# A change to a kernel

A Trainium2 kernel in raw Bass for eight cores. Each change is traced through the code before it is run; then its result is given, and at the end why.

## The inputs

The reference program's inputs, by name, type and shape, before any split over the cores:

~~~text
x: float32 [64, 64, 256]
ctx_2048: float32 [64, 64, 256]
L0_xattn_ln_w: float32 [256]
L0_xattn_ln_b: float32 [256]
L0_xattn_wq: float32 [2048, 256]
L0_xattn_wq_scale: float32 []
L0_xattn_q_in_scale: float32 [256]
L0_xattn_wqx: float32 [2048, 256]
L0_xattn_wqx_scale: float32 []
L0_xattn_qx_in_scale: float32 [256]
L0_xattn_wk: float32 [1024, 256]
L0_xattn_wk_scale: float32 []
L0_xattn_k_in_scale: float32 [256]
L0_xattn_wv: float32 [1024, 256]
L0_xattn_wv_scale: float32 []
L0_xattn_v_in_scale: float32 [256]
L0_xattn_w_kv_x: float32 [2048, 256]
L0_xattn_qln_w: float32 [128]
L0_xattn_qln_b: float32 [128]
L0_xattn_kln_w: float32 [128]
L0_xattn_kln_b: float32 [128]
L0_xattn_qxln_w: float32 [128]
L0_xattn_qxln_b: float32 [128]
L0_xattn_kxln_w: float32 [128]
L0_xattn_kxln_b: float32 [128]
L0_xattn_wproj: float32 [256, 4096]
L0_xattn_proj_w_scale: float32 []
L0_xattn_proj_in_scale: float32 []
L0_xattn_proj_smooth: float32 [4096]
L0_ffn_gate_w: float32 [8, 256]
L0_ffn_w1: float32 [8, 256, 176]
L0_ffn_w3: float32 [8, 256, 176]
L0_ffn_w2: float32 [8, 176, 256]
L0_ffn_sw1: float32 [256, 352]
L0_ffn_sw3: float32 [256, 352]
L0_ffn_sw2: float32 [352, 256]
~~~

## The kernel

This version passes the check below. Parts that the changes do not touch are left out, as marked.

~~~python
from contextlib import ExitStack
import concourse.bass as bass
from concourse import mybir
F32 = mybir.dt.float32
F16 = mybir.dt.float16
BF16 = mybir.dt.bfloat16
U16 = mybir.dt.uint16
ALU = mybir.AluOpType
ACT = mybir.ActivationFunctionType
AX = mybir.AxisListType
P = 128
H = 256
KC = H // P
NH, G = 16, 8
E, I, SI = 8, 176, 352
NE = E + SI // I
FI = NE * I
NU = -(-FI // 256)
NB = -(-FI // 512)
BLK = 512
CORES = 8
TILES = 32 // CORES
QUADS = 4 * TILES
EPS = 1e-5
FP8_MAX = 448.0
SCALE = float(P) ** -0.5
FP8_MIN_NORMAL = 2.0 ** -6
ROUND3 = 24.0
V_IN, V_LNW, V_LNB = 0, 8, 10
V_QLN, V_KLN, V_QXLN, V_KXLN = 12, 14, 16, 18
V_SMOOTH, V_WS, V_PW, V_PI = 20, 52, 56, 57
NV = 58
TQ, TK, TV, TX = range(4)
ATTN_COLS = 6144
QKV_AT = {TQ: 0, TK: 2048, TV: 3072, TX: 4096}
UP_AT = {(0, "mid"): (0,), (1, "early"): (1,), (1, "mid"): (2,), (1, "late"): (3,), (2, "early"): (4,), (2, "mid"): (5,),
         (3, "early"): (6,)}
DOWN_AT = {(1, "early"): (0,), (1, "mid"): (1,), (1, "late"): (2,), (2, "early"): (3,), (2, "mid"): (4,), (3, "early"): (5,),
           (3, "end"): (6,)}
UP_AT_DRAIN = {(0, "mid"): (0,), (0, "late"): (1,), (1, "fill"): (2,), (1, "mid"): (3,), (1, "late"): (4,), (2, "early"): (5,), (2, "late"): (6,)}
GATE_AT_DRAIN = {(0, "mid"): (0,), (1, "early"): (1,), (1, "mid"): (2,), (1, "late"): (3,), (2, "early"): (4,), (3, "early"): (5, 6)}
TANH_AT_DRAIN = {(0, "mid"): (0,), (1, "early"): (1,), (1, "mid"): (2,), (1, "late"): (3,), (2, "early"): (4,), (2, "mid"): (5,), (3, "early"): (6,)}
DOWN_AT_DRAIN = {(1, "late"): (0,), (2, "early"): (1,), (2, "late"): (2, 3), (3, "end"): (4, 5)}
UP_AT_LAST = {(0, "early"): (0, 1), (0, "mid"): (2,), (0, "late"): (3,), (1, "early"): (4,), (1, "mid"): (5,), (1, "late"): (6,)}
TANH_AT_LAST = UP_AT_LAST
GATE_AT_LAST = {(0, "early"): (0,), (0, "mid"): (1, 2), (0, "late"): (3,), (1, "early"): (4,), (1, "mid"): (5,), (1, "late"): (6,)}
DOWN_AT_LAST = {(1, "early"): (0, 1), (1, "mid"): (2,), (1, "late"): (3,), (2, "late"): (4,), (3, "end"): (5, 6)}
DEPTH = 4
def back(t, j, d):
    return t + (j - d) // 4, (j - d) % 4
def bass_xattn_moe(nc, x, cond, wqT, wkT, wvT, wqxT, wkvT, wprojT, w1T, w3T, w2, gateT, vecs, in_rows, out):
    es = ExitStack()
    with es:
        def sb(name, shape, dt=F32):
            return es.enter_context(nc.sbuf_tensor(name, shape, dt))
        def sem(name):
            return es.enter_context(nc.semaphore(name))
        w_attn = sb("w_attn", [P, KC, ATTN_COLS], F16)
        w_kv = sb("w_kv", [P, KC, 2048])
        w_proj = sb("w_proj", [P, 32, H], BF16)
        w_up = sb("w_up", [P, 2, KC, 256 * NU])
        w_down = sb("w_down", [P, 2 * NU, H])
        w_gate = sb("w_gate", [P, KC, E])
        vec = sb("vec", [P, NV])
        ident = sb("ident", [P, P])
        ident16 = sb("ident16", [P, P], BF16)
        expert_rows = sb("expert_rows", [P, 2 * NU * P], BF16)
        tri = sb("tri", [P, E, E])
        minus_half = sb("minus_half", [P, 12])
# ... lines 70 to 106 left out
        ex = sb("ex", [P, 8, 64])
        rsum = sb("rsum", [P, 8])
        rinv = sb("rinv", [P, 8])
        probs = sb("probs", [P, 4, P])
        pT = sb("pT", [P, 4, 2, P])
        cat = sb("cat", [P, 8, P], BF16)
        catm = sb("catm", [P, 8, P], BF16)
        catq = sb("catq", [P, 8, P], BF16)
        x1 = sb("x1", [P, H])
        x1keep = sb("x1keep", [P, H])
        f_stat = sb("f_stat", [P, 6])
        f_mv = sb("f_mv", [P, 2])
        f_r = sb("f_r", [P, 1])
        xn = sb("xn", [P, H])
        xnT = sb("xnT", [P, 2, KC, P])
        g_col = sb("g_col", [P, 8])
        g_sh = sb("g_sh", [P, E])
        g_ex = sb("g_ex", [P, E])
        g_sc = sb("g_sc", [P, E])
        g_gt = sb("g_gt", [P, E, E])
        g_eq = sb("g_eq", [P, E, E])
        g_rank = sb("g_rank", [P, E])
        g_sel = sb("g_sel", [P, E])
        comb = sb("comb", [P, E])
        rest = sb("rest", [P, E])
        comb3 = sb("comb3", [P, 4, 32], BF16)
        combT = sb("combT", [P, P], BF16)
        combs = sb("combs", [P, 2 * NU, P])
        th = sb("th", [P, DEPTH, 2, P])
        gu = sb("gu", [P, DEPTH, 2, P])
        act_ff = sb("act_ff", [P, DEPTH, 2, P])
        yout = sb("yout", [P, H])
        bank = [es.enter_context(nc.psum_tensor(f"bank{i}", [P, 512], F32)) for i in range(8)]
        P_BANK, T_BANK, S_BANK, V_BANK, H_BANK, Y_BANK = (0, 1), (2, 3), 4, 5, 6, 7
        s_vec, s_wd, s_wg = sem("vec_in"), sem("wdown_in"), sem("wgate_in")
        s_attn = [sem(f"wattn_in{j}") for j in range(4)]
        s_wkv = [sem(f"wkv_in{j}") for j in range(2)]
        s_wp = [sem(f"wproj_in{j}") for j in range(4)]
        s_up = sem("wup_in")
        s_rows = sem("scale_rows_in")
        const_step = sem("const_step")
        tab_step = sem("tab_step")
        pad_zeroed = sem("pad_zeroed")
        apart = sem("apart")
        x_in, c_in, r_in, out_sent = sem("x_in"), sem("cond_in"), sem("res_in"), sem("out_sent")
        z_transposed, c_transposed = sem("z_transposed"), sem("cond_transposed")
        proj_done, qk_transposed, scores_done = sem("proj_done"), sem("qk_transposed"), sem("scores_done")
        p_transposed, pv_done, o_done = sem("p_transposed"), sem("pv_done"), sem("o_done")
        xn_transposed, gate_done, comb_transposed = sem("xn_transposed"), sem("gate_done"), sem("comb_transposed")
        spread_done, up_done, down_done = sem("spread_done"), sem("up_done"), sem("down_done")
        zT_ready, condT_ready, raw_ready, v_ready = sem("zT_ready"), sem("condT_ready"), sem("raw_ready"), sem("v_ready")
        qkT_ready, exp_done, pT_ready, cat_scaled = sem("qkT_ready"), sem("exp_done"), sem("pT_ready"), sem("cat_scaled")
        xnT_ready, gexp_done, combT_ready = sem("xnT_ready"), sem("gate_exp_done"), sem("combT_ready")
        combs_ready, tanh_done = sem("combs_ready"), sem("tanh_done")
        first_in = sem("first_in")
        ln1_step, xqkv_step, xx_step = sem("ln1_step"), sem("xqkv_step"), sem("xx_step")
        stats_done, soft_step, quant_step = sem("stats_done"), sem("soft_step"), sem("quant_step")
        xhat_ready, xhat_act, xhat_pool = sem("xhat_ready"), sem("xhat_act"), sem("xhat_pool")
        o_added, ln2_step, gate_step = sem("o_added"), sem("ln2_step"), sem("gate_step")
        gated, out_ready, comb3_ready = sem("gated"), sem("out_ready"), sem("comb3_ready")
        ln1_pow, ln2_pow, rstd_step, p_ready = sem("ln1_pow"), sem("ln2_pow"), sem("rstd_step"), sem("p_ready")
        x1_kept, act_ready = sem("x1_kept"), sem("act_ready")
        def by(per, t, k):
            return max(0, min(per * t + k, per * TILES))
        def has(t, j=0):
            return 0 <= 4 * t + j < QUADS
        def ffn(t):
            return 0 <= t < TILES
        def in_drain(f):
            return f >= TILES - 2
        def last_tile(f):
            return f == TILES - 1
        def ups(f, j, place):
            if not ffn(f):
                return ()
            return (UP_AT_LAST if last_tile(f) else UP_AT_DRAIN if in_drain(f) else UP_AT).get((j, place), ())
        def gates(f, j, place):
            if not ffn(f):
                return ()
            return (GATE_AT_LAST if last_tile(f) else GATE_AT_DRAIN if in_drain(f) else UP_AT).get((j, place), ())
        def tanhs(f, j, place):
            if not ffn(f):
                return ()
            return (TANH_AT_LAST if last_tile(f) else TANH_AT_DRAIN if in_drain(f) else UP_AT).get((j, place), ())
        def earlier(u):
            return u + DEPTH * ((NU - 1 - u) // DEPTH)
        def downs(f, j, place):
            if not ffn(f):
                return ()
            return (DOWN_AT_LAST if last_tile(f) else DOWN_AT_DRAIN if in_drain(f) else DOWN_AT).get((j, place), ())
        def values_bank(t, half):
            return bank[Y_BANK if half and t < 2 else V_BANK]
        def logits(f):
            return bank[S_BANK][:, 0:E] if last_tile(f) else bank[H_BANK][:, 256:256 + E]
        def up_bank(f, u):
            banks = (V_BANK, P_BANK[1], P_BANK[0], H_BANK) if last_tile(f) else (H_BANK, *P_BANK) if in_drain(f) else (H_BANK,)
            return bank[banks[u % len(banks)]]
        def run(eng, step):
            for j in (0, 1, 2, 3):
                step(-1, j)
            for t in range(TILES + 2):
                for j in range(4):
                    step(t, j)
        def spread_to(f, q, a, b):
            where = (T_BANK[0], S_BANK, T_BANK[1], T_BANK[0]) if last_tile(f) else (T_BANK[0], Y_BANK, T_BANK[0], T_BANK[0])
            return bank[where[q]][:, P * a:P * b]
        block = es.enter_context(nc.Block())
        @block.sync
        def _(sp):
            sp.dma_start(xin[:, :], x[0:P, :]).then_inc(x_in, 16)
            sp.dma_start(scale_rows[:, :, :], in_rows.rearrange("p (a n) -> p a n", a=4)).then_inc(s_rows, 16)
            sp.dma_start(vec[:, :], vecs).then_inc(s_vec, 16)
            def load_kv(h):
                for c0 in (512 * h, 1024 + 512 * h):
                    sp.dma_start(w_kv[:, :, c0:c0 + BLK], wkvT[:, c0:c0 + BLK].rearrange("(c p) n -> p c n", p=P))\
                      .then_inc(s_wkv[h], 16)
            sp.dma_start(cin[:, :], cond[0:P, :]).then_inc(c_in, 16)
            sp.dma_start(xres[:, :], x[0:P, :]).then_inc(r_in, 16)
            def next_input(t):
                sp.wait_ge(ln1_step, by(6, t, 3))
                sp.dma_start(xin[:, :], x[bass.ts(t + 1, P), :]).then_inc(x_in, 16)
            def condition(t):
                sp.wait_ge(c_transposed, by(1, t - 1, 1))
                sp.dma_start(cin[:, :], cond[bass.ts(t, P), :]).then_inc(c_in, 16)
            def residual(t):
                sp.wait_ge(o_added, by(4, t - 1, 4))
                sp.dma_start(xres[:, :], x[bass.ts(t, P), :]).then_inc(r_in, 16)
            def tile_loads(t):
                if t < TILES:
                    condition(t)
                if t < TILES - 1:
                    next_input(t)
                if t < TILES:
                    residual(t)
                sp.wait_ge(out_ready, by(1, t - 2, 1))
                sp.dma_start(out[bass.ts(t - 2, P), :], yout[:, :]).then_inc(out_sent, 16)
            next_input(0)
            sp.wait_ge(s_attn[0], 48)
            sp.wait_ge(s_attn[1], 48)
            load_kv(0)
            load_kv(1)
            condition(1)
            sp.dma_start(w_gate[:, :, :], gateT.rearrange("(c p) n -> p c n", p=P)).then_inc(s_wg, 16)
            for w, src in enumerate((w1T, w3T)):
                sp.dma_start(w_up[:, w, :, 0:FI], src.rearrange("(c p) n -> p c n", p=P)).then_inc(s_up, 16)
            next_input(1)
            full = FI // P
            sp.dma_start(w_down[:, 0:full, :], w2[0:full * P, :].rearrange("(c p) n -> p c n", p=P)).then_inc(s_wd, 16)
            sp.dma_start(w_down[0:FI - full * P, full, :], w2[full * P:FI, :]).then_inc(s_wd, 16)
            residual(1)
            for t in range(2, TILES + 2):
                tile_loads(t)
            sp.wait_ge(out_sent, 16 * TILES)
        @block.gpsimd
        def _(pool):
            done = [0]
            def made(instruction):
                instruction.then_inc(const_step, 1)
                done[0] += 1
                pool.wait_ge(const_step, done[0])
            def load_attn(j, ty, src, c0, n):
                at = QKV_AT[ty] + c0
                pool.dma_start(w_attn[:, :, at:at + n], src[:, c0:c0 + n].rearrange("(c p) n -> p c n", p=P))\
                    .then_inc(s_attn[j], 16)
            def load_self(h):
                load_attn(h, TQ, wqT, 1024 * h, 1024)
                load_attn(h, TK, wkT, 512 * h, 512)
                load_attn(h, TV, wvT, 512 * h, 512)
            def load_proj(j):
                pool.dma_start(w_proj[:, 8 * j:8 * j + 8, :], wprojT[1024 * j:1024 * j + 1024, :]
                               .rearrange("(c p) n -> p c n", p=P)).then_inc(s_wp[j], 16)
            made(pool.memset(minus_half[:, :], -0.5))
            load_attn(0, TK, wkT, 0, 512)
            load_attn(0, TQ, wqT, 0, 1024)
            def identity(m):
                made(pool.memset(m[:, :], 0.0))
                made(pool.affine_select(out=m[:, :], in_=m[:, :], compare_op=ALU.not_equal, fill=1.0, base=0,
                                        pattern=[[-1, P]], channel_multiplier=1))
            identity(ident)
            load_attn(0, TV, wvT, 0, 512)
            def expert_band(q):
                rows = expert_rows[32 * q:32 * q + 32, :]
                made(pool.affine_select(out=rows, in_=rows, compare_op=ALU.is_ge, fill=0.0, base=0,
                                        pattern=[[1, 2 * NU * P]], channel_multiplier=-I))
                made(pool.affine_select(out=rows, in_=rows, compare_op=ALU.is_ge, fill=0.0, base=I - 1,
                                        pattern=[[-1, 2 * NU * P]], channel_multiplier=I))
            def setup_later(t, j):
                if (t, j) == (-1, 0):
                    made(pool.memset(eps_head[:, :, :], P * EPS))
                if (t, j) == (-1, 1):
                    load_self(1)
                if (t, j) == (-1, 2):
                    load_attn(2, TX, wqxT, 0, 1024)
                    load_attn(3, TX, wqxT, 1024, 1024)
                if (t, j) == (0, 0):
                    made(pool.memset(pT[:, :, :, :], 0.0))
                if (t, j) == (0, 1):
                    load_proj(0)
                    load_proj(1)
                if (t, j) == (0, 2):
                    load_proj(2)
                    load_proj(3)
                if (t, j) == (0, 3):
                    made(pool.memset(expert_rows[:, :], 1.0))
                    expert_band(0)
                if (t, j) == (1, 0):
                    pool.wait_ge(ln1_pow, by(4, t + 1, 2))
                    identity(ident16)
                    expert_band(1)
                if (t, j) == (1, 1):
                    pool.wait_ge(ln1_pow, by(4, t + 1, 4))
                    expert_band(2)
                if (t, j) == (1, 2):
                    made(pool.memset(tri[:, :, :], 1.0))
                    pool.wait_ge(p_ready, by(4, t, j))
                    made(pool.affine_select(out=tri[:, :, :], in_=tri[:, :, :], compare_op=ALU.is_ge, fill=0.0, base=-1,
                                            pattern=[[1, E], [-1, E]], channel_multiplier=0))
                    made(pool.memset(comb3[:, :, :], 0.0))
                    made(pool.memset(comb3[:, 0, E:NE], 0.5))
            def power(s, dst, src, per, t, k):
                pool.tensor_scalar(dst, src, 1.0, EPS, ALU.mult, ALU.add).then_inc(s, 1)
                pool.wait_ge(s, by(per, t, k + 1))
                pool.tensor_tensor(dst, dst, minus_half[:, 0:1], ALU.pow).then_inc(s, 1)
            def step(t, j):
                def weigh(place):
                    f = t - 2
                    for u in gates(f, j, place):
                        pool.wait_ge(gated, by(14, f, 2 * u + 2))
                        pool.wait_ge(combs_ready, by(NB, f, u // 2 + 1))
                        if u >= DEPTH:
                            pool.wait_ge(down_done, by(NU, f, u - DEPTH + 1))
                        else:
                            pool.wait_ge(down_done, by(NU, f - 1, earlier(u) + 1))
                        pool.tensor_tensor(act_ff[:, u % DEPTH, :, :], gu[:, u % DEPTH, :, :], combs[:, 2 * u:2 * u + 2, :],
                                           ALU.mult).then_inc(act_ready, 1)
                if ffn(t - 1) and j == 3:
                    pool.wait_ge(ln2_step, by(3, t - 1, 2))
                    pool.sem_inc(apart, 1)
                    power(ln2_pow, f_r[:, :], f_mv[:, 1:2], 2, t - 1, 0)
                if j > 0:
                    weigh("early")
                if has(t, j):
                    b = j % 2
                    me, mo = stats[:, b, :, 1], stats[:, b, :, 4]
                    pool.wait_ge(stats_done, by(4, t, j + 1))
                    t2, j2 = back(t, j, 2)
                    pool.wait_ge(xhat_ready, by(4, t2, j2 + 1))
                    pool.wait_ge(xhat_act, by(4, t2, j2 + 1))
                    k = 11 * j
                    pool.tensor_tensor(st_a[:, :], stats[:, b, :, 2], stats[:, b, :, 5], ALU.add).then_inc(rstd_step, 1)
                    pool.tensor_tensor(st_b[:, :], me, mo, ALU.subtract).then_inc(rstd_step, 1)
                    pool.tensor_tensor(minus_mean[:, b, :], me, mo, ALU.add).then_inc(rstd_step, 1)
                    pool.wait_ge(rstd_step, by(44, t, k + 1))
                    pool.tensor_tensor(st_a[:, :], st_a[:, :], eps_head[:, j, :], ALU.add).then_inc(rstd_step, 1)
                    pool.wait_ge(rstd_step, by(44, t, k + 2))
                    pool.tensor_tensor(st_b[:, :], st_b[:, :], st_b[:, :], ALU.mult).then_inc(rstd_step, 1)
# ... lines 363 to 391 left out
                if has(t + 1) and j == 0:
                    pool.wait_ge(ln1_step, by(6, t + 1, 2))
                    pool.sem_inc(apart, 1)
                    power(ln1_pow, ln_r[:, :], ln_mv[:, 1:2], 4, t + 1, 0)
                if has(t + 1) and j == 1:
                    pool.wait_ge(ln1_step, by(6, t + 1, 5))
                    pool.sem_inc(apart, 1)
                    power(ln1_pow, ln_r[:, :], ln_mv[:, 1:2], 4, t + 1, 2)
                if ffn(t - 1) and not last_tile(t - 1) and j == 3:
                    pool.wait_ge(o_added, by(4, t - 1, 4))
# ... lines 402 to 407 left out
        def _(act):
            act.wait_ge(const_step, 1)
            act.activation(g_ex[:, :], minus_half[:, 0:E], ACT.Exp)
            act.wait_ge(tab_step, 3)
            def step(t, j):
# ... lines 413 to 416 left out
                def evac_T(blk):
                    ln = (V_KXLN if cross1 else V_KLN) if blk == 0 else (V_QXLN if cross1 else V_QLN)
                    act.wait_ge(qk_transposed, by(12, t1, 3 * j1 + blk + 1))
                    if blk == 0:
                        act.wait_ge(scores_done, by(4, t2, j2 + 1))
                    tb = T_BANK[blk % 2]
                    act.activation(qkT[:, 4 * blk:4 * blk + 4, :].rearrange("p a b -> p (a b)"), bank[tb][:, :],
                                   ACT.Identity, scale=ln_scale[:, (ln - V_QLN) // 2:(ln - V_QLN) // 2 + 1],
                                   bias=vec[:, ln + 1:ln + 2]).then_inc(qkT_ready, 1)
                def evac_raw(blk):
                    act.wait_ge(proj_done, by(16, t, 4 * j + blk + 1))
                    act.wait_ge(qk_transposed, by(12, t2, 3 * j2 + blk + 1))
                    act.activation(raw[:, b, 4 * blk:4 * blk + 4, :].rearrange("p a b -> p (a b)"),
                                   bank[P_BANK[blk % 2]][:, :], ACT.Copy).then_inc(raw_ready, 1)
                def evac_values():
                    if not has(t, j):
                        return
                    act.wait_ge(proj_done, by(16, t, 4 * j + 4))
                    act.wait_ge(pv_done, by(8, t - 1, 2 * j + 2))
                    sc = sigma[:, TV:TV + 1] if j < 2 else 1.0
                    act.activation(vals[:, j, :], bank[P_BANK[1]][:, :], ACT.Copy, scale=sc).then_inc(v_ready, 1)
                def spread_out(q):
                    if q == 0:
                        act.wait_ge(act_ready, by(NU, t - 3, NU))
                    n = min(4, 2 * NU - 4 * q)
                    act.wait_ge(spread_done, by(NB, t - 2, q + 1))
                    act.activation(combs[:, 4 * q:4 * q + n, :].rearrange("p c n -> p (c n)"),
                                   spread_to(t - 2, q, 0, n), ACT.Copy).then_inc(combs_ready, 1)
                def scale_cat(half):
                    if not has(t2, j2):
                        return
                    act.wait_ge(pv_done, by(8, t2, 2 * j2 + half + 1))
                    t3, j3 = back(t, j, 3)
                    act.wait_ge(quant_step, by(20, t3, 5 * j3 + 5))
                    for i in range(4):
                        lc = 4 * half + i
                        last = act.activation(cat[:, lc, :], values_bank(t, half)[:, i * P:i * P + P], ACT.Copy,
                                              scale=inv_smooth[:, 8 * j2 + lc:8 * j2 + lc + 1])
                    last.then_inc(cat_scaled, 1)
                def tanh(place):
                    f = t - 2
                    for u in tanhs(f, j, place):
                        act.wait_ge(up_done, by(NU, f, u + 1))
                        if u >= DEPTH:
                            act.wait_ge(gated, by(14, f, 2 * (u - DEPTH) + 1))
                        else:
                            act.wait_ge(gated, by(14, f - 1, 2 * earlier(u) + 1))
                        act.activation(th[:, u % DEPTH, :, :].rearrange("p c n -> p (c n)"), up_bank(f, u)[:, 0:256], ACT.Tanh,
                                       scale=0.5).then_inc(tanh_done, 1)
# ... lines 466 to 480 left out
                if ffn(t - 1) and j == 3:
                    act.wait_ge(xn_transposed, by(1, t - 1, 1))
                    act.wait_ge(up_done, by(NU, t - 3, NU))
                    act.activation(xnT[:, (t - 1) % 2, :, :].rearrange("p c n -> p (c n)"), bank[T_BANK[0]][:, 0:H],
                                   ACT.Copy).then_inc(xnT_ready, 1)
# ... lines 486 to 502 left out
                    act.wait_ge(proj_done, by(16, t - 1, 16))
                    act.activation(condT[:, :, :].rearrange("p c n -> p (c n)"), bank[T_BANK[0]][:, 0:H],
                                   ACT.Copy).then_inc(condT_ready, 1)
                if j == 0:
                    scale_cat(0)
                if ffn(t - 2) and j == 0:
                    act.wait_ge(comb_transposed, by(1, t - 2, 1))
                    act.wait_ge(spread_done, by(NB, t - 3, NB))
                    act.activation(combT[:, :], bank[T_BANK[1]][:, 0:64].bitcast(BF16), ACT.Copy).then_inc(combT_ready, 1)
                if has(t1, j1):
                    act.wait_ge(soft_step, by(16, t1, 4 * j1 + 2))
                    act.wait_ge(p_ready, by(4, t2, j2 + 1))
                    act.activation(ex[:, :, :], shifted[:, :, :], ACT.Exp, scale=SCALE).then_inc(exp_done, 1)
                if j > 0:
                    evac_values()
                if j > 0:
                    scale_cat(0)
                if last_tile(t - 2) and j == 0:
                    spread_out(0)
                    spread_out(1)
                    spread_out(2)
                tanh("mid")
                if ffn(t - 2) and not last_tile(t - 2) and j == 0:
                    spread_out(0)
                if j == 0:
                    evac_values()
                if ffn(t - 1) and j == 3:
                    act.wait_ge(gate_step, by(17, t - 1, 2))
                    act.activation(g_ex[:, :], g_sh[:, :], ACT.Exp).then_inc(gexp_done, 1)
                if ffn(t - 2) and not last_tile(t - 2) and j == 1:
                    spread_out(2)
                if ffn(t - 2) and j == (1 if last_tile(t - 2) else 2):
                    spread_out(3)
                if has(t, j):
                    act.wait_ge(rstd_step, by(44, t, 11 * j + 11))
                    for h in range(4, 8):
                        last = act.activation(raw[:, b, h, :], raw[:, b, h, :], ACT.Identity, scale=rstd[:, b, h:h + 1],
                                              bias=shift[:, b, h:h + 1])
                    last.then_inc(xhat_act, 1)
                scale_cat(1)
                tanh("late")
            run(act, step)
        @block.vector
        def _(dve):
            dve.memset(w_up[:, :, :, FI:256 * NU], 0.0).then_inc(pad_zeroed, 1)
            dve.memset(w_down[96:128, 2 * NU - 1, :], 0.0).then_inc(pad_zeroed, 1)
            in_scales = vec[:, V_IN:V_IN + 8].rearrange("p (a c) -> p a c", c=KC)
            def peaks():
                dve.wait_ge(s_rows, 16)
                dve.tensor_reduce(in_peak[:, :], scale_rows[:, :, :], AX.X, ALU.max, apply_absolute_value=True).then_inc(tab_step, 1)
            def tables():
                dve.wait_ge(tab_step, 1)
                dve.tensor_scalar(in_peak[:, :], in_peak[:, :], 1e-30, None, ALU.max).then_inc(tab_step, 1)
                dve.wait_ge(s_vec, 16)
                dve.reciprocal(inv_in[:, :], vec[:, V_IN:V_IN + 8])
                dve.reciprocal(inv_smooth[:, :], vec[:, V_SMOOTH:V_SMOOTH + 32])
                dve.tensor_scalar(ln_scale[:, :], vec[:, V_QLN:V_QLN + 8:2], float(P) ** 0.5, None, ALU.mult)
                dve.tensor_tensor(out_scale[:, :], vec[:, V_PW:V_PW + 1], vec[:, V_PI:V_PI + 1], ALU.mult).then_inc(tab_step, 1)
                dve.wait_ge(tab_step, 3)
                dve.reciprocal(in_unit[:, :], in_peak[:, :])
                dve.tensor_tensor(sigma[:, :], in_peak[:, :], vec[:, V_WS:V_WS + 4], ALU.mult).then_inc(tab_step, 1)
                dve.wait_ge(tab_step, 4)
                dve.tensor_tensor(in_factor[:, :, :], in_scales, in_unit[:, :].unsqueeze(2).broadcast_to([P, 4, KC]), ALU.mult)
                dve.reciprocal(isig[:, :], sigma[:, :]).then_inc(tab_step, 1)
                dve.wait_ge(tab_step, 5)
                dve.scalar_tensor_tensor(eps_ty[:, :], isig[:, :], P * EPS, isig[:, :], ALU.mult, ALU.mult)\
                   .then_inc(tab_step, 1)
                dve.wait_ge(tab_step, 6)
                dve.wait_ge(const_step, 4)
                for h0, h1, jj, ty in ((0, 4, 0, TK), (4, 12, 0, TQ), (4, 12, 2, TX)):
                    last = dve.tensor_copy(eps_head[:, jj:jj + 2, h0:h1],
                                           eps_ty[:, ty:ty + 1].unsqueeze(2).broadcast_to([P, 2, h1 - h0]))
                last.then_inc(tab_step, 1)
            def norm_stats(s, per, t, k, src, stat, mv):
                dve.bn_stats(stat[:, :], src[:, :]).then_inc(s, 1)
                dve.wait_ge(s, by(per, t, k + 1))
                dve.sem_inc(apart, 1)
                dve.bn_aggr(mv[:, :], stat[:, :]).then_inc(s, 1)
            def split_input(s, t, tys, k=0):
                def hi():
                    dve.wait_ge(s, by(8, t, k + 6))
                    if s is xqkv_step:
                        dve.wait_ge(proj_done, by(16, t - 1, 8))
                    else:
                        dve.wait_ge(proj_done, by(16, t - 1, 16))
                    for ty in tys:
                        for c in range(KC):
                            last = dve.tensor_scalar(xp[:, ty, 0, c, :], xq[:, ty, c, :], in_factor[:, ty, c:c + 1], None,
                                                     ALU.mult)
                    last.then_inc(s, 1)
                def lo():
                    dve.wait_ge(s, by(8, t, k + 7))
                    for ty in tys:
                        for c in range(KC):
                            last = dve.scalar_tensor_tensor(xp[:, ty, 1, c, :], xq[:, ty, c, :], in_factor[:, ty, c:c + 1],
                                                            xp[:, ty, 0, c, :], ALU.mult, ALU.subtract)
                    last.then_inc(s, 1)
                return hi, lo
            def quantise(s, t, src, mask, dst, per, k, wait_dst):
                def clip():
                    dve.tensor_scalar(src, src, FP8_MAX, -FP8_MAX, ALU.min, ALU.max).then_inc(s, 1)
                def binade():
                    dve.wait_ge(s, by(per, t, k + 1))
                    dve.tensor_scalar(mask.bitcast(U16), src.bitcast(U16), 0x7F80, None, ALU.bitwise_and).then_inc(s, 1)
                def magic():
                    dve.wait_ge(s, by(per, t, k + 2))
                    dve.tensor_scalar(mask, mask, FP8_MIN_NORMAL, ROUND3, ALU.max, ALU.mult).then_inc(s, 1)
                def push():
                    dve.wait_ge(s, by(per, t, k + 3))
                    dve.tensor_tensor(src, src, mask, ALU.add).then_inc(s, 1)
                def pull():
                    dve.wait_ge(s, by(per, t, k + 4))
                    wait_dst()
                    dve.tensor_tensor(dst, src, mask, ALU.subtract).then_inc(s, 1)
                return clip, binade, magic, push, pull
            def step(t, j):
# ... lines 619 to 623 left out
                def nothing():
                    return None
# ... lines 626 to 632 left out
                def head_stats(blk):
                    if not has(t, j):
                        return
                    dve.wait_ge(raw_ready, by(12, t, 3 * j + blk + 1))
                    if blk == 0:
                        dve.wait_ge(rstd_step, by(44, t2, 11 * j2 + 11))
                    for h in range(4 * blk, 4 * blk + 4):
                        last = dve.bn_stats(stats[:, b, h, :], raw[:, b, h, :])
                    if blk == 2:
                        last.then_inc(stats_done, 1)
                def normalise():
                    if not has(t, j):
                        return
                    dve.wait_ge(rstd_step, by(44, t, 11 * j + 9))
                    for h in range(4):
                        last = dve.tensor_scalar(raw[:, b, h, :], raw[:, b, h, :], minus_mean[:, b, h:h + 1], rstd[:, b, h:h + 1],
                                                 ALU.add, ALU.mult)
                    last.then_inc(xhat_ready, 1)
                def finish(f):
                    dve.wait_ge(down_done, by(NU, f, NU))
                    if not last_tile(f):
                        dve.wait_ge(x1_kept, by(1, f, 1))
                    dve.wait_ge(out_sent, by(16, f - 1, 16))
                    dve.tensor_tensor(yout[:, :], bank[Y_BANK][:, 0:H], (x1 if last_tile(f) else x1keep)[:, :], ALU.add)\
                       .then_inc(out_ready, 1)
# ... lines 658 to 663 left out
                def gate_unit(place):
                    fu = t - 2
                    for u in gates(fu, j, place):
                        dve.wait_ge(tanh_done, by(NU, fu, u + 1))
                        if u >= DEPTH:
                            dve.wait_ge(act_ready, by(NU, fu, u - DEPTH + 1))
                        else:
                            dve.wait_ge(act_ready, by(NU, fu - 1, earlier(u) + 1))
                        gated_u = gu[:, u % DEPTH, :, :].rearrange(flat)
                        dve.scalar_tensor_tensor(gated_u, th[:, u % DEPTH, :, :].rearrange(flat), 1.0, up_bank(fu, u)[:, 0:256],
                                                 ALU.add, ALU.mult).then_inc(gated, 1)
                        dve.wait_ge(gated, by(14, fu, 2 * u + 1))
                        dve.tensor_tensor(gated_u, gated_u, up_bank(fu, u)[:, 256:512], ALU.mult).then_inc(gated, 1)
                def scaled_input(ty):
                    for c in range(KC):
                        last = dve.tensor_scalar(xs[:, ty, c, :], zT[:, c, :], inv_in[:, 2 * ty + c:2 * ty + c + 1], None, ALU.mult)
                    return last
                xclip = xbinade = xmagic = xpush = xpull = xhi = xlo = nothing
                def first_inputs():
                    for i, ty in enumerate((TK, TQ, TV)):
                        scaled_input(ty).then_inc(first_in, 1)
                        dve.wait_ge(first_in, 8 * i + 1)
                        for part in quantise(first_in, 0, xs[:, ty].rearrange(flat), xm[:, ty].rearrange(flat),
                                             xq[:, ty].rearrange(flat), 8, 8 * i + 1, nothing):
                            part()
                        for part in split_input(first_in, 0, (ty,), 8 * i):
                            part()
                    dve.wait_ge(first_in, 24)
                    dve.sem_inc(xqkv_step, 8)
                if has(t) and has(t + 1) and j == 2:
                    whole = "p a b c -> p (a b c)"
                    xclip, xbinade, xmagic, xpush, xpull = quantise(
                        xqkv_step, t + 1, xs[:, 0:3].rearrange(whole), xm[:, 0:3].rearrange(whole),
                        xq[:, 0:3].rearrange(whole), 8, 1, nothing)
                if has(t) and j == 0:
                    xclip, xbinade, xmagic, xpush, xpull = quantise(
                        xx_step, t, xs[:, 3].rearrange(flat), xm[:, 3].rearrange(flat),
                        xq[:, 3].rearrange(flat), 8, 1, nothing)
                    xhi, xlo = split_input(xx_step, t, (TX,))
                yhi = ylo = nothing
                if has(t) and has(t + 1) and j == 3:
                    yhi, ylo = split_input(xqkv_step, t + 1, (TQ, TK, TV))
                due = ffn(t - 2) and j == 0
                def rank_greater():
                    if due:
                        dve.wait_ge(gate_step, by(17, t - 2, 5))
                        dve.tensor_tensor(g_gt[:, :, :], sc_f, sc_e, ALU.is_gt).then_inc(gate_step, 1)
                def rank_equal():
                    if due:
                        dve.tensor_tensor(g_eq[:, :, :], sc_f, sc_e, ALU.is_equal).then_inc(gate_step, 1)
                def rank_before():
                    if due:
                        dve.wait_ge(const_step, 18)
                        dve.wait_ge(gate_step, by(17, t - 2, 7))
                        dve.tensor_tensor(g_eq[:, :, :], g_eq[:, :, :], tri[:, :, :], ALU.mult).then_inc(gate_step, 1)
                def rank_ahead():
                    if due:
                        dve.wait_ge(gate_step, by(17, t - 2, 8))
                        dve.tensor_tensor(g_gt[:, :, :], g_gt[:, :, :], g_eq[:, :, :], ALU.add).then_inc(gate_step, 1)
                def rank_sum():
                    if due:
                        dve.wait_ge(gate_step, by(17, t - 2, 9))
                        dve.tensor_reduce(g_rank[:, :], g_gt[:, :, :], AX.X, ALU.add).then_inc(gate_step, 1)
                def select():
                    if due:
                        dve.wait_ge(gate_step, by(17, t - 2, 10))
                        dve.scalar_tensor_tensor(g_sel[:, :], g_rank[:, :], 1.5, g_sc[:, :], ALU.is_lt,
                                                 ALU.mult).then_inc(gate_step, 1)
                def select_sum():
                    if due:
                        dve.wait_ge(gate_step, by(17, t - 2, 11))
                        dve.tensor_reduce(g_col[:, 3:4], g_sel[:, :], AX.X, ALU.add).then_inc(gate_step, 1)
                def select_inverse():
                    if due:
                        dve.wait_ge(gate_step, by(17, t - 2, 12))
                        dve.reciprocal(g_col[:, 4:5], g_col[:, 3:4]).then_inc(gate_step, 1)
                def weights():
                    if due:
                        dve.wait_ge(gate_step, by(17, t - 2, 13))
                        dve.tensor_scalar(comb[:, :], g_sel[:, :], g_col[:, 4:5], 0.5, ALU.mult, ALU.mult).then_inc(gate_step, 1)
                def weights_high():
                    if due:
                        dve.wait_ge(gate_step, by(17, t - 2, 14))
                        dve.wait_ge(comb_transposed, by(1, t - 3, 1))
                        dve.tensor_copy(comb3[:, 0, 0:E], comb[:, :]).then_inc(gate_step, 1)
                def weights_rest():
                    if due:
                        dve.wait_ge(gate_step, by(17, t - 2, 15))
                        dve.tensor_tensor(rest[:, :], comb[:, :], comb3[:, 0, 0:E], ALU.subtract).then_inc(gate_step, 1)
                def weights_middle():
                    if due:
                        dve.wait_ge(gate_step, by(17, t - 2, 16))
                        dve.tensor_copy(comb3[:, 1, 0:E], rest[:, :]).then_inc(gate_step, 1)
                def weights_low():
                    if due:
                        dve.wait_ge(gate_step, by(17, t - 2, 17))
                        dve.tensor_tensor(comb3[:, 2, 0:E], rest[:, :], comb3[:, 1, 0:E], ALU.subtract).then_inc(comb3_ready, 1)
# ... lines 761 to 785 left out
                if has(t + 1) and j == 1:
                    dve.wait_ge(ln1_pow, by(4, t + 1, 2))
                    dve.tensor_scalar(yln[:, :], xin[:, :], ln_mv[:, 0:1], ln_r[:, :], ALU.subtract, ALU.mult).then_inc(ln1_step, 1)
                if has(t + 1) and j == 2:
                    dve.wait_ge(ln1_pow, by(4, t + 1, 4))
                    dve.wait_ge(z_transposed, by(1, t, 1))
                    dve.tensor_scalar(zln[:, :], yln[:, :], ln_mv[:, 0:1], ln_r[:, :], ALU.subtract, ALU.mult).then_inc(ln1_step, 1)
# ... lines 793 to 818 left out
                if has(t + 1) and j == 0:
                    dve.wait_ge(x_in, by(16, t + 1, 16))
                    dve.wait_ge(ln1_pow, by(4, t, 3))
                    dve.wait_ge(ln1_step, by(6, t, 6))
                    norm_stats(ln1_step, 6, t + 1, 0, xin, ln_stat, ln_mv)
# ... lines 824 to 898 left out
        def _(pe):
            pe.wait_ge(const_step, 3)
            def transposes(dst, src, n):
                for i in range(n):
                    last = nc.tensor.transpose(bank[dst][:, i * P:i * P + P], src(i), ident[:, :])
                return last
            def step(t, j):
# ... lines 906 to 936 left out
                def project(blk):
                    if blk == 0:
                        pe.wait_ge(raw_ready, by(12, t1, 3 * j1 + 3))
                        if j == 0 and t == 0:
                            pe.wait_ge(first_in, 8)
                        elif j == 0:
                            pe.wait_ge(xqkv_step, by(8, t, 8))
                        if j == 2:
                            pe.wait_ge(condT_ready, by(1, t, 1))
                        if t == 0 and cross:
                            pe.wait_ge(s_wkv[j - 2], 32)
                        elif t == 0:
                            pe.wait_ge(s_attn[j], 48)
                    elif blk == 1:
                        if (t, j) == (0, 0):
                            pe.wait_ge(first_in, 16)
                        if j == 2:
                            pe.wait_ge(xx_step, by(8, t, 8))
                        if t == 0 and cross:
                            pe.wait_ge(s_attn[j], 16)
                        pe.wait_ge(v_ready, by(4, t1, j1 + 1))
                    else:
                        pe.wait_ge(raw_ready, by(12, t, 3 * j + blk - 1))
                    if (t, j, blk) == (0, 0, 3):
                        pe.wait_ge(first_in, 24)
                    dst = bank[P_BANK[blk % 2]][:, :]
                    if cross and blk in (0, 3):
                        c0 = (1024 if blk == 3 else 0) + 512 * (j % 2)
                        for c in range(KC):
                            last = nc.tensor.matmul(dst, condT[:, c, :], w_kv[:, c, c0:c0 + BLK],
                                                    start=(c == 0), stop=(c == KC - 1))
                    else:
                        h = j % 2
                        ty, c0 = {0: (TK, 512 * h), 3: (TV, 512 * h)}.get(blk, (TX if cross else TQ, 1024 * h + 512 * (blk - 1)))
                        at = QKV_AT[ty] + c0
                        for c in range(KC):
                            for part in range(2):
                                last = nc.tensor.matmul(dst, xp[:, ty, part, c, :], w_attn[:, c, at:at + BLK],
                                                        start=(c == 0 and part == 0), stop=(c == KC - 1 and part == 1))
                    last.then_inc(proj_done, 1)
# ... lines 977 to 1013 left out
                def down(fu, u):
                    pe.wait_ge(act_ready, by(NU, fu, u + 1))
                    if u == 0 and last_tile(fu):
                        pe.wait_ge(out_ready, by(1, fu - 1, 1))
                    elif u == 0:
                        pe.wait_ge(combs_ready, by(NB, fu, 2))
                    for ch in range(2):
                        last = nc.tensor.matmul(bank[Y_BANK][:, 0:H], act_ff[:, u % DEPTH, ch, :], w_down[:, 2 * u + ch, :],
                                                start=(u == 0 and ch == 0), stop=(u == NU - 1 and ch == 1))
                    last.then_inc(down_done, 1)
                def spread(q):
                    if q == 0:
                        pe.wait_ge(combT_ready, by(1, t - 2, 1))
                        pe.wait_ge(qkT_ready, by(12, t1, 3 * j1 + 3))
                        pe.wait_ge(xnT_ready, by(1, t - 2, 1))
                        if has(t):
                            pe.wait_ge(condT_ready, by(1, t, 1))
                    elif q == 1 and t == 2:
                        pe.wait_ge(cat_scaled, by(8, 1, 4))
                    elif q == 1 and not last_tile(t - 2):
                        pe.wait_ge(out_ready, by(1, t - 3, 1))
                    elif q == 2 and not last_tile(t - 2):
                        pe.wait_ge(combs_ready, by(NB, t - 2, 1))
                        pe.wait_ge(qkT_ready, by(12, t1, 3 * j1 + 3))
                    elif q == 3:
                        pe.wait_ge(combs_ready, by(NB, t - 2, 1 if last_tile(t - 2) else 3))
                        pe.wait_ge(qkT_ready, by(12, t1, 3 * j1 + 3))
                        if has(t + 1):
                            pe.wait_ge(zT_ready, by(1, t + 1, 1))
                    for i in range(4 * q, min(4 * q + 4, 2 * NU)):
                        last = nc.tensor.matmul(spread_to(t - 2, q, i % 4, i % 4 + 1),
                                                expert_rows[:, P * i:P * i + P], combT[:, :], start=True, stop=True)
                    last.then_inc(spread_done, 1)
                def feed(place):
                    for u in ups(t - 2, j, place):
                        up(u)
                    for u in downs(t - 2, j, place):
                        down(t - 2, u)
                if (t, j) == (2, 1):
                    pe.wait_ge(s_wd, 32)
                if (t, j) == (1, 3):
                    pe.wait_ge(s_wg, 16)
                if (t, j) == (2, 0):
                    pe.wait_ge(s_up, 32)
                    pe.wait_ge(const_step, 18)
                    pe.wait_ge(pad_zeroed, 2)
                if has(t, j):
                    project(0)
                if has(t1, j1):
                    transpose_qk(0)
                if has(t, j):
                    project(1)
                if has(t1, j1):
                    transpose_qk(1)
                if has(t, j):
                    project(2)
                if has(t1, j1):
                    transpose_qk(2)
                feed("early")
                if ffn(t - 1) and j == 3:
                    pe.wait_ge(ln2_step, by(3, t - 1, 3))
                    pe.wait_ge(combs_ready, by(NB, t - 2, NB))
                    pe.wait_ge(qkT_ready, by(12, t1, 3 * j1 + 3))
                    transposes(T_BANK[0], lambda i: xn[:, i * P:i * P + P], 2).then_inc(xn_transposed, 1)
                if has(t2, j2):
                    pe.wait_ge(p_ready, by(4, t2, j2 + 1))
                    pe.wait_ge(qkT_ready, by(12, t1, 3 * j1 + 2))
                    transposes(T_BANK[1], lambda i: probs[:, i, :], 4).then_inc(p_transposed, 1)
                if has(t1, j1):
                    pe.wait_ge(qkT_ready, by(12, t1, 3 * j1 + 3))
                    t4, j4 = back(t, j, 4)
                    pe.wait_ge(o_added, by(4, t4, j4 + 1))
                    for g in range(4):
                        for bt in range(2):
                            last = nc.tensor.matmul(bank[S_BANK][:, P * g + 64 * bt:P * g + 64 * bt + 64],
                                                    qkT[:, 4 + 2 * g + bt, :],
                                                    qkT[:, g, 64 * bt:64 * bt + 64], start=True, stop=True)
                    last.then_inc(scores_done, 1)
                if has(t + 1) and j == 2:
                    pe.wait_ge(ln1_step, by(6, t + 1, 6))
                    pe.wait_ge(qkT_ready, by(12, t1, 3 * j1 + 3))
                    transposes(T_BANK[0], lambda i: zln[:, i * P:i * P + P], 2).then_inc(z_transposed, 1)
                if has(t, j):
                    project(3)
                if has(t) and j == 0:
                    pe.wait_ge(c_in, by(16, t, 16))
                    pe.wait_ge(qkT_ready, by(12, t1, 3 * j1 + 3))
                    transposes(T_BANK[0], lambda i: cin[:, i * P:i * P + P], 2).then_inc(c_transposed, 1)
                feed("fill")
                if has(t2, j2):
                    values(0)
# ... lines 1105 to 1133 left out
                if ffn(t - 2) and j == 0:
                    spread(0)
                    spread(1)
                    if last_tile(t - 2):
                        spread(2)
                        down(t - 3, NU - 1)
                if ffn(t - 2) and j == (1 if last_tile(t - 2) else 2):
                    spread(3)
# ... lines 1142 to 1145 left out
def kernel(**a):
# ... lines 1147 to 1152 left out
    def turned(w):
        return np.ascontiguousarray(w.T)
    def inner(w, s):
        return np.ascontiguousarray(np.concatenate([np.transpose(w, (1, 0, 2)).reshape(H, E * I), s], axis=1))
    def column(v):
        return v.reshape(-1, P).T
    def spread(v):
        return np.broadcast_to(v.reshape(1, 1), (P, 1))
# ... lines 1161 to 1173 left out
    def token_share(v, core):
        return v.reshape(-1, H)[core * TILES * P:(core + 1) * TILES * P]
    per_core = [{"x": token_share(a["x"], core), "cond": token_share(a["ctx_2048"], core), **shared} for core in range(CORES)]
    nc = bacc.Bacc("TRN2", target_bir_lowering=False, num_devices=1)
    args = [nc.dram_tensor(f"in_{n}", v.shape, mybir.dt.from_np(v.dtype), kind="ExternalInput").ap()
            for n, v in per_core[0].items()]
    out = nc.dram_tensor("out", (TILES * P, H), F32, kind="ExternalOutput").ap()
# ... lines 1181 to 1185 left out
~~~

## The check

Each version is built for the chip and then run in the instruction-level simulator with its race detector on. The run must end, and the outputs must be finite and agree with the reference within bounds. A version can fail by a data race, a semaphore race, a deadlock, NaN or inf, wrong values, a read of memory that it has not written, or a refusal by the build. The simulator fills memory that was never written with NaN and refuses most reads of bytes that still belong to an earlier tile. The race detector takes semaphore waits and drains, with what follows from them, as order. Queue order serves between TensorE's matmuls and transposes, except in the row-tile case below; on another engine it does not order a compute instruction's write after an earlier compute instruction's read, whatever the distance. It also counts as data races, when nothing orders them, two engines on one PSUM bank and 32-partition quadrant, reads included; two matmuls from different row tiles of one tiling mode into one bank and quadrant; and two Pool instructions in which different Q7 cores both read or both write the same 16 partitions, the cores being counted from each operand's start partition. A wait on an engine's compute instruction covers its earlier compute instructions. Most reads of SBUF or PSUM bytes last written under another tensor's name are refused, padding included.

## Change 1, to the kernel above

~~~diff
--- before.py
+++ after.py
@@ -148,6 +148,7 @@
         tab_step = sem("tab_step")
         pad_zeroed = sem("pad_zeroed")
         apart = sem("apart")
+        band_made, bands_copied = sem("band_made"), sem("bands_copied")
         x_in, c_in, r_in, out_sent = sem("x_in"), sem("cond_in"), sem("res_in"), sem("out_sent")
         z_transposed, c_transposed = sem("z_transposed"), sem("cond_transposed")
         proj_done, qk_transposed, scores_done = sem("proj_done"), sem("qk_transposed"), sem("scores_done")
@@ -254,6 +255,9 @@
             sp.dma_start(w_down[:, 0:full, :], w2[0:full * P, :].rearrange("(c p) n -> p c n", p=P)).then_inc(s_wd, 16)
             sp.dma_start(w_down[0:FI - full * P, full, :], w2[full * P:FI, :]).then_inc(s_wd, 16)
             residual(1)
+            sp.wait_ge(band_made, 1)
+            for q in range(1, 4):
+                sp.dma_start(expert_rows[32 * q:32 * q + 32, :], expert_rows[0:32, :]).then_inc(bands_copied, 16)
             for t in range(2, TILES + 2):
                 tile_loads(t)
             sp.wait_ge(out_sent, 16 * TILES)
@@ -284,12 +288,13 @@
                                         pattern=[[-1, P]], channel_multiplier=1))
             identity(ident)
             load_attn(0, TV, wvT, 0, 512)
-            def expert_band(q):
-                rows = expert_rows[32 * q:32 * q + 32, :]
+            def expert_band():
+                rows = expert_rows[0:32, :]
+                pool.wait_ge(pad_zeroed, 3)
                 made(pool.affine_select(out=rows, in_=rows, compare_op=ALU.is_ge, fill=0.0, base=0,
                                         pattern=[[1, 2 * NU * P]], channel_multiplier=-I))
-                made(pool.affine_select(out=rows, in_=rows, compare_op=ALU.is_ge, fill=0.0, base=I - 1,
-                                        pattern=[[-1, 2 * NU * P]], channel_multiplier=I))
+                pool.affine_select(out=rows, in_=rows, compare_op=ALU.is_ge, fill=0.0, base=I - 1,
+                                   pattern=[[-1, 2 * NU * P]], channel_multiplier=I).then_inc(band_made, 1)
             def setup_later(t, j):
                 if (t, j) == (-1, 0):
                     made(pool.memset(eps_head[:, :, :], P * EPS))
@@ -306,16 +311,11 @@
                 if (t, j) == (0, 2):
                     load_proj(2)
                     load_proj(3)
-                if (t, j) == (0, 3):
-                    made(pool.memset(expert_rows[:, :], 1.0))
-                    expert_band(0)
+                if (t, j) == (0, 0):
+                    expert_band()
                 if (t, j) == (1, 0):
                     pool.wait_ge(ln1_pow, by(4, t + 1, 2))
                     identity(ident16)
-                    expert_band(1)
-                if (t, j) == (1, 1):
-                    pool.wait_ge(ln1_pow, by(4, t + 1, 4))
-                    expert_band(2)
                 if (t, j) == (1, 2):
                     made(pool.memset(tri[:, :, :], 1.0))
                     pool.wait_ge(p_ready, by(4, t, j))
@@ -544,6 +544,7 @@
             run(act, step)
         @block.vector
         def _(dve):
+            dve.memset(expert_rows[0:32, :], 1.0).then_inc(pad_zeroed, 1)
             dve.memset(w_up[:, :, :, FI:256 * NU], 0.0).then_inc(pad_zeroed, 1)
             dve.memset(w_down[96:128, 2 * NU - 1, :], 0.0).then_inc(pad_zeroed, 1)
             in_scales = vec[:, V_IN:V_IN + 8].rearrange("p (a c) -> p a c", c=KC)
@@ -713,7 +714,7 @@
                         dve.tensor_tensor(g_eq[:, :, :], sc_f, sc_e, ALU.is_equal).then_inc(gate_step, 1)
                 def rank_before():
                     if due:
-                        dve.wait_ge(const_step, 18)
+                        dve.wait_ge(const_step, 12)
                         dve.wait_ge(gate_step, by(17, t - 2, 7))
                         dve.tensor_tensor(g_eq[:, :, :], g_eq[:, :, :], tri[:, :, :], ALU.mult).then_inc(gate_step, 1)
                 def rank_ahead():
@@ -1055,8 +1056,9 @@
                     pe.wait_ge(s_wg, 16)
                 if (t, j) == (2, 0):
                     pe.wait_ge(s_up, 32)
-                    pe.wait_ge(const_step, 18)
-                    pe.wait_ge(pad_zeroed, 2)
+                    pe.wait_ge(const_step, 12)
+                    pe.wait_ge(pad_zeroed, 3)
+                    pe.wait_ge(bands_copied, 48)
                 if has(t, j):
                     project(0)
                 if has(t1, j1):
~~~

### Trace

1. The hunks, in order.
 - Two semaphores are added: `band_made`, `bands_copied`.
 - SP, after `residual(1)`: a wait on `band_made` 1, then three DMAs copying `expert_rows[0:32]` to partitions 32, 64 and 96, each adding 16 to `bands_copied`.
 - Pool `expert_band()`: partitions 0:32 only, a wait on `pad_zeroed` 3, first select through `made`, second incrementing `band_made`.
 - Pool `setup_later`: the (0,3) memset and band go, the band moves to (0,0), and `expert_band(1)` and `expert_band(2)` go, the latter with its `ln1_pow` wait.
 - DVE: a leading memset of `expert_rows[0:32]` to 1.0, third `pad_zeroed` increment.
 - DVE `rank_before`: `const_step` 18 becomes 12.
 - PE at (2,0): `const_step` 12, `pad_zeroed` 3, `bands_copied` 48.

2. Shapes. NE = 8 + 2 = 10, FI = 1760, NU = 7, NB = 4. `expert_rows` holds 2*7*128 = 1792 BF16 columns on 128 partitions. No buffer grows, and two more semaphores leave the printed declarations below the 256 on the core, of which some are reserved.

3. Do the `const_step` numbers match? Old: `minus_half` 1, `ident` 2 and 3, `eps_head` 4, `pT` 5, rows memset 6, band 0 7 and 8, `ident16` 9 and 10, band 1 11 and 12, band 2 13 and 14, `tri` 15 and 16, `comb3` 17 and 18. New: 1, 2 and 3, 4, `pT` 5, first select 6, `ident16` 7 and 8, `tri` 9 and 10, `comb3` 11 and 12. The total is 12, which is the constant in both changed waits. The other printed waits (1, 3, 4) name instructions whose numbers did not move. Every `made` waits for its own count, so increments stay in order, and 12 is still reached only after the last `comb3` memset.

4. Does the new Pool band have ordered inputs? DVE issues `dve.memset(expert_rows[0:32, :], 1.0)` and then the two pad memsets, all on `pad_zeroed`. Pool waits for 3, the full total, so the first select reads completed ones. `made` then does `pool.wait_ge(const_step, 6)` before the second select rewrites the rows. Both operands start at partition 0, so cores 0 and 1 serve them in both instructions. The memset is an ordinary SBUF write on VectorE, under the same tensor name.

5. The second select has no Pool wait after it. Could a later Pool instruction or reader race with it? No later printed Pool instruction touches `expert_rows`. SP waits on `band_made` before reading. PE reaches it through SP: `bands_copied` 48 follows DMAs issued after that wait. The missing local wait therefore leaves no printed reader exposed.

6. The three DMAs. Each has a 32-partition outer dim on both sides, contiguous 1792-element rows, BF16 on both sides and no cast, which HWDGE on SP accepts. Sources overlap only as reads. Destinations 32:64, 64:96 and 96:128 are disjoint from each other and from the source. The Trainium skill's DMA page warns that a shared completion semaphore makes intermediate values ambiguous; the only wait is for 3*16 = 48, which requires all three complete. Nothing else increments `bands_copied`.

7. Did any earlier access to partitions 32:128 remain unordered? The old full memset is deleted, so those bytes have only the DMA writer. The first printed reader is `spread(0)` for tile 0, at PE (2,0), behind the wait for 48. All 128 rows are written by then, so no NaN remains.

8. Values. For each old band the select used base 0 on a slice starting at 32q, so the printed recipe gives a pattern relative to the slice. Row e keeps columns with 176e <= n <= 176e + 175: row 0 keeps 0 to 175, row 5 keeps 880 to 1055, row 9 keeps 1584 to 1759, row 31 keeps none. Copying band 0 to bands 1 and 2 yields the same rows. Is band 3 harmful, having been all ones before? It multiplies `combT` rows 96 to 127, which come from `comb3[:, 3, :]`. Pool zeroes all of `comb3`, and DVE writes only indices 0, 1 and 2. A finite zero times either 0 or 1 gives 0, so sums are unchanged.

9. Does PE waiting on SP form a cycle? SP reaches the new wait after `residual(1)`, which needs `o_added` = by(4,0,4) = 4. PE at (1,3) already waits on `ln2_step` by(3,0,3) = 3 for tile 0's `xn`, whose normalisation needs tile 0's finished residual sum; the `o_added` producer is in omitted lines, but this dependency puts that sum before (2,0). `next_input(1)` needs `ln1_step` by(6,1,3) = 9, an early normalisation of tile 1. The band itself is at Pool (0,0) and needs only DVE's leading memsets. SP can therefore issue all copies before PE stops at (2,0).

10. Later SP trips: t = 2 starts with `condition(2)` on `c_transposed` by(1,1,1) = 2, reached in PE (1,0), and then `next_input(2)` and `residual(2)`. They sit behind copies that no later SP load has to precede. The last trip, t = 5, only sends output tile 3 and is unchanged.

11. Removed waits. At (1,1) `pool.wait_ge(ln1_pow, by(4, 2, 4))` waited for 12, Pool's own power count. Does `ln_r` rely on it? DVE waits for `ln1_pow` 12 before writing `zln`, that write raises `ln1_step`, and the next `norm_stats` waits for by(6,2,6) = 18. Pool's next power on `ln_r` waits for `ln1_step` by(6,3,2) = 20, after that. The same chain holds in trips that never had the removed wait. The wait before `identity(ident16)` remains, as does the one on `p_ready` at (1,2).

12. Other moved Pool completions. The deleted `made` calls at (0,3), (1,0) and (1,1) also paused Pool. Printed later Pool work has its own waits: `rstd_step` between its arithmetic steps, `xhat_ready` and `xhat_act` before buffer reuse. Lines 363 to 391 and 402 to 407 are left out, and nothing printed shows reliance on a pause. `ident16` is still inside the `const_step` 12 wait that PE makes at (2,0).

13. `pad_zeroed` elsewhere. PE's 3 covers both weight pads and the rows memset. The w_down DMA writes partitions 0:96 of chunk 13 and the memset writes 96:128, still disjoint.

14. Weighing. No certain or possible fault was followed to a failure. The riskiest new access is PE's read of the copied bands at (2,0); `pe.wait_ge(bands_copied, 48)`, chained to `sp.wait_ge(band_made, 1)`, closes it. The remaining doubt lies in omitted waits on `const_step` or the omitted Pool lines. The forecast is a pass.

Verdict before the run: it passes the check (chance of passing: 90 in 100).

### Result

The version passed the check. It also gave the right result on a Trainium2 chip.

## Why change 1 passed

A near version deadlocked:

~~~text
DeadlockException: Deadlock detected!
simulate(): machine quiescent with 5 timeline(s) still parked — deadlock:
  Core 0: PE is stuck at I-3613 (EventSemaphore, just before kernel.py:975): const_step (Sem115) is 12 and must be >= 13. Everything found on this core that adds to it has run; PL I-379 (Memset, kernel.py:325) is the last in program order.
  Core 0: DVE is stuck at I-2262 (EventSemaphore, just before kernel.py:719): const_step (Sem115) is 12 and must be >= 13. Everything found on this core that adds to it has run; PL I-379 (Memset, kernel.py:325) is the last in program order.
[cut]
~~~

From that version to this one:

~~~diff
--- before.py
+++ after.py
@@ -715,5 +715,5 @@
                 def rank_before():
                     if due:
-                        dve.wait_ge(const_step, 13)
+                        dve.wait_ge(const_step, 12)
                         dve.wait_ge(gate_step, by(17, t - 2, 7))
                         dve.tensor_tensor(g_eq[:, :, :], g_eq[:, :, :], tri[:, :, :], ALU.mult).then_inc(gate_step, 1)
@@ -1057,5 +1057,5 @@
                 if (t, j) == (2, 0):
                     pe.wait_ge(s_up, 32)
-                    pe.wait_ge(const_step, 13)
+                    pe.wait_ge(const_step, 12)
                     pe.wait_ge(pad_zeroed, 3)
                     pe.wait_ge(bands_copied, 48)
~~~

The easiest place to break is the recount of `const_step`. The passing kernel made 18 counted Pool instructions. The change removes six: the rows memset, the first band's second select (now on `band_made`) and two selects each in bands 1 and 2. That leaves `minus_half` 1, `ident` 2 and 3, `eps_head` 4, `pT` 5, the first select 6, `ident16` 7 and 8, `tri` 9 and 10, `comb3` 11 and 12. Both readers now say `wait_ge(const_step, 12)`.

The near version differed only in those two numbers, 13 for 12. Its message says `const_step` is 12 and must be >= 13, and that every instruction found that adds to it has run. It names PE's wait and DVE's wait in `rank_before`. Two of five parked timelines are printed.

The deciding rule comes from the code and the message: a wait above the total of all increments never ends. Too low a number would instead name a count that is reached before the last `comb3` memset (not run).

The copied rows are held by another chain: DVE's memset to `pad_zeroed` 3, the selects to `band_made` 1, then three DMAs to `bands_copied` 48, which PE awaits. The DMA page of the Trainium skill says that only the full increment means all data landed; 48 is the full sum of three.

The trace in hindsight. The forecast was right. Step 3 decided it by listing all twelve counted Pool instructions and matching the constant in both waits; the near version's message reports the same 12. Steps 4 to 7 close the new path for the rows, and step 8 closes band 3, whose ones became a copy multiplied by zeros of `comb3[:, 3, :]`. Step 9 inferred the `o_added` order from a left-out producer, and step 12 left the omitted Pool lines open. The passing run settles both for the simulator's check, and the separate chip run gave the right result.

To carry over. When a change removes instructions that increment a running semaphore or moves one to another semaphore, list every remaining increment in order and compare the total with each literal wait, on every engine that reads it.
